# A change to a kernel

A Trainium2 kernel in Tile. Each change is traced through the code before it is run; then its result is given, and at the end why.

## The inputs

The reference program's inputs, by name, type and shape:

~~~text
x: float32 [16, 192, 32, 32]
L0_conv_ln_w: float32 [192]
L0_conv_ln_b: float32 [192]
L0_conv_w_up: float32 [192, 768]
L0_conv_b_up: float32 [768]
L0_conv_conv_k: float32 [384, 4]
L0_conv_conv_b: float32 [384]
L0_conv_w_q: float32 [384, 384]
L0_conv_w_k: float32 [384, 384]
L0_conv_w_i: float32 [1152, 12]
L0_conv_b_i: float32 [12]
L0_conv_w_f: float32 [1152, 12]
L0_conv_b_f: float32 [12]
L0_conv_skip: float32 [384]
L0_conv_mh_w: float32 [384]
L0_conv_mh_b: float32 [384]
L0_conv_w_down: float32 [384, 192]
L0_conv_b_down: float32 [192]
L0_conv_w_lin: float32 [192, 192]
L0_conv_b_lin: float32 [192]
L0_conv_conv2_w: float32 [192, 192, 3, 3]
L0_conv_conv2_b: float32 [192]
L0_conv_bn_g: float32 [192]
L0_conv_bn_b: float32 [192]
L1_conv_norm_w: float32 [192]
L1_conv_norm_b: float32 [192]
L1_conv_skip_scale: float32 [1]
L1_conv_in_proj_w: float32 [768, 192]
L1_conv_conv_w: float32 [384, 4]
L1_conv_conv_b: float32 [384]
L1_conv_x_proj_w: float32 [44, 384]
L1_conv_dt_proj_w: float32 [384, 12]
L1_conv_dt_proj_b: float32 [384]
L1_conv_A_log: float32 [384, 16]
L1_conv_D: float32 [384]
L1_conv_out_proj_w: float32 [192, 384]
L1_conv_proj_w: float32 [192, 192]
L1_conv_proj_b: float32 [192]
L2_conv_w: float32 [192, 1, 3, 3]
L2_conv_b: float32 [192]
L2_conv_gamma: float32 [192]
L2_conv_beta: float32 [192]
L3_conv_W_in: float32 [192, 768]
L3_conv_b_in: float32 [768]
L3_conv_conv_w: float32 [384, 1, 4, 4]
L3_conv_conv_b: float32 [384]
L3_conv_x_proj_w: float32 [4, 44, 384]
L3_conv_dt_proj_w: float32 [4, 384, 12]
L3_conv_dt_proj_b: float32 [4, 384]
L3_conv_A_log: float32 [4, 384, 16]
L3_conv_Ds: float32 [4, 384]
L3_conv_ln_g: float32 [384]
L3_conv_ln_b: float32 [384]
L3_conv_W_out: float32 [384, 192]
L3_conv_b_out: float32 [192]
L3_conv_dw_w: float32 [192, 1, 3, 3]
L3_conv_dw_b: float32 [192]
L3_conv_bn_g: float32 [192]
L3_conv_bn_b: float32 [192]
L3_conv_bn_mean: float32 [192]
L3_conv_bn_var: float32 [192]
L3_conv_pw_w: float32 [192, 192]
L3_conv_pw_b: float32 [192]
L3_conv_r_w: float32 [2, 192]
L3_conv_r_b: float32 [2]
~~~

## The kernel

This version passes the check below. Parts that the changes do not touch are left out, as marked.

~~~python
import math
import numpy as np
import concourse.bacc as bacc
import concourse.bass as bass
import concourse.tile as tile
from concourse import mybir
from concourse.bass_utils import run_bass_kernel_spmd
F32 = mybir.dt.float32
AF = mybir.ActivationFunctionType
ALU = mybir.AluOpType
AX = mybir.AxisListType
PSUM = bass.MemoryType.PSUM
DRAM = bass.MemoryType.DRAM
ADD, SUB, MUL, MAX, MIN, POW = ALU.add, ALU.subtract, ALU.mult, ALU.max, ALU.min, ALU.pow
C = 192
HP = 96
DI = 384
S = 1024
W = 32
NH, DH = 12, 32
NS, RK = 16, 12
XD = RK + 2 * NS
U = 512
NCH = U // 128
EPS = 1e-5
LNEXP = "natural_log_exp_and_others"
class Pack:
    def __init__(self, parts):
        self.parts, self.cols, self.at = parts, [], {}
    def add(self, name, a):
        a = np.asarray(a, np.float32)
        self.at[name] = (sum(c.shape[1] for c in self.cols), a.shape[1])
        self.cols.append(a)
    def vec(self, name, v):
# ... lines 35 to 38 left out
        self.add(name, v)
    def array(self):
        return np.ascontiguousarray(np.concatenate(self.cols, axis=1))
def shape_constants():
    k, k0 = Pack(128), Pack(128)
    k.add("ident", np.eye(128))
    k.add("ones384", np.full((128, 128), 1.0 / DI))
# ... lines 46 to 48 left out
    k.add("group", g)
    k.add("ones192", np.full((128, HP), 1.0 / C))
    s, t = np.arange(128)[:, None], np.arange(128)[None, :]
    k0.add("mask", np.where(s <= t, 0.0, -1e30))
# ... lines 53 to 55 left out
    k0.add("bd", bd.reshape(128, 132))
# ... lines 57 to 59 left out
    k0.add("sel", sel.reshape(128, 384))
    reset = np.ones((128, U))
    reset[:, ::128] = 0.0
    k0.add("reset", reset)
    k.add("eps", np.full((128, 1), EPS))
    k.add("one", np.ones((128, 1)))
    k.add("mhalf", np.full((128, 48), -0.5))
    return k, k0
def lay_out(a):
    p96, p128 = Pack(HP), Pack(128)
    for n in ("ln_w", "ln_b", "b_down", "b_lin", "conv2_b", "bn_g", "bn_b"):
        p96.vec("0" + n, a["L0_conv_" + n])
    for n in ("b_up", "conv_k", "conv_b", "skip", "mh_w", "mh_b"):
# ... lines 73 to 76 left out
    p128.add("0gates", gates)
    for n in ("norm_w", "norm_b", "proj_b"):
        p96.vec("1" + n, a["L1_conv_" + n])
    p96.add("1skip_scale", np.broadcast_to(a["L1_conv_skip_scale"].reshape(1, 1), (HP, 1)))
# ... lines 81 to 87 left out
    p96.add("3r_b", np.broadcast_to(a["L3_conv_r_b"].reshape(1, 2), (HP, 2)))
# ... lines 89 to 99 left out
    wif = np.zeros((3 * DI, 44), np.float32)
# ... lines 101 to 103 left out
    arrays = {
        "x": a["x"].reshape(-1, C, S),
# ... lines 106 to 124 left out
        "w3_x": in128(a["L3_conv_x_proj_w"].transpose(2, 0, 1).reshape(DI, 4 * XD)),
# ... lines 126 to 130 left out
    return arrays, p96.at, p128.at, const.at, const0.at
def halves(n=S, step=512):
    return [slice(i, i + step) for i in range(0, n, step)]
def finish(steps):
    for _ in steps:
        pass
class Side:
    def __init__(self):
        self.tasks, self.counts = [], {}
    def add(self, kind, steps, start, end):
        self.tasks.append([kind, steps, start, end, 0])
    def tick(self, now):
        for task in self.tasks:
            kind, steps, start, end, done = task
            if now < start:
                continue
            share = self.counts.get(kind, 24) * (now - start) / (end - start)
            while now >= end or task[4] < share:
                try:
                    next(steps)
                except StopIteration:
                    self.counts[kind] = task[4] + 1
                    task[0] = None
                    break
                task[4] += 1
# ... lines 156 to 161 stand in the diff
        self.carry_in, self.carry_out = carry_in, carry_out
        self.c, self.ready = {}, False
class Program:
    def __init__(self, tc, ins, out, at):
        self.tc, self.nc, self.ins, self.out = tc, tc.nc, ins, out
        self.at96, self.at128, self.atc, self.atc0 = at
        self.nb = ins["x"].shape[0]
    def v96(self, name, i=0, n=1):
        o = self.at96[name][0]
        return self.p96[:, o + i : o + i + n]
    def v128(self, name, i=0, n=1):
        o = self.at128[name][0]
        return self.p128[:, o + i : o + i + n]
    def k(self, name, parts=128):
        o, n = self.atc[name]
        return self.const[:parts, o : o + n]
    def k0(self, name, parts=128):
        o, n = self.atc0[name]
# ... lines 180 to 187 left out
    def pow_mhalf(self, v):
        p, n = v.shape
        self.nc.gpsimd.tensor_tensor(v, v, self.k("mhalf", p)[:, :n], POW)
    def run(self):
        tc, nc = self.tc, self.nc
        with tc.tile_pool(name="const", bufs=1) as cp, tc.tile_pool(name="scratch", bufs=1, space=DRAM) as dp:
# ... lines 194 to 196 left out
            self.y0 = dp.tile([self.nb, HP, 2, S], F32, name="y0")
            self.x2 = dp.tile([self.nb, HP, 2, S], F32, name="x2")
            self.y2 = dp.tile([self.nb, HP, 2, S], F32, name="y2")
            self.x3 = dp.tile([self.nb, HP, 2, S], F32, name="x3d")
            self.x1 = dp.tile([self.nb, HP, 2, S], F32, name="x1d")
            self.xf1 = dp.tile([self.nb, HP, 2, S], F32, name="xf1d")
            self.sz3 = dp.tile([2, 2, 128, 3, 512], F32, name="sz3")
# ... lines 204 to 208 left out
    def batch_norm(self, pool, g, b, into):
        nc = self.nc
        for m in range(2):
# ... lines 212 to 214 left out
            nc.vector.tensor_scalar(r, mv[:, 1:2], EPS, None, ADD)
            self.pow_mhalf(r)
            nc.vector.tensor_tensor(into[:, m, 0:1], r, self.v96(g, m), MUL)
            t = pool.tile([HP, 1], F32, name="bnt")
            nc.vector.tensor_tensor(t, mv[:, 0:1], into[:, m, 0:1], MUL)
            nc.vector.tensor_tensor(into[:, m, 1:2], self.v96(b, m), t, SUB)
    def group_norm(self, pool, psum, x):
# ... lines 222 to 224 left out
        for m in range(2):
            for i, h in enumerate(halves()):
                nc.vector.bn_stats(st[:, m, i], x[:, m, h])
            nc.vector.bn_aggr(mv[:, m], st[:, m].rearrange("p a b -> p (a b)"))
        ps = psum.tile([128, 512], F32, name="mm")
        nc.tensor.matmul(ps[:HP, :2], self.k("group", HP), mv[:, :, 0], start=True, stop=True)
        mean = pool.tile([HP, 2], F32, name="gnmean")
        nc.vector.tensor_copy(mean, ps[:HP, :2])
        d = pool.tile([HP, 2], F32, name="gnd")
        nc.vector.tensor_tensor(d, mv[:, :, 0], mean, SUB)
# ... lines 235 to 237 left out
        ps = psum.tile([128, 512], F32, name="mm")
        nc.tensor.matmul(ps[:HP, :2], self.k("group", HP), q, start=True, stop=True)
        r = pool.tile([HP, 2], F32, name="gnr")
        nc.vector.tensor_scalar(r, ps[:HP, :2], EPS, None, ADD)
        self.pow_mhalf(r)
        return mean, r, d
    def layer_norm(self, pool, psum, xs, outs, ones, p, n):
        nc = self.nc
        mean = psum.tile([128, 512], F32, name="mm")
        for i, x in enumerate(xs):
            nc.tensor.matmul(mean[:p, :n], ones, x, start=i == 0, stop=i == len(xs) - 1)
        for x, o in zip(xs, outs):
            nc.vector.tensor_tensor(o, x, mean[:p, :n], SUB)
        var = psum.tile([128, 512], F32, name="mm")
        for i, o in enumerate(outs):
            sq = pool.tile([128, 512], F32, name="lnsq", bufs=1)
            nc.scalar.activation(sq[:p, :n], o, AF.Square)
            nc.tensor.matmul(var[:p, :n], ones, sq[:p, :n], start=i == 0, stop=i == len(xs) - 1)
        r = pool.tile([128, 512], F32, name="lnr", bufs=1)
        nc.scalar.activation(r[:p, :n], var[:p, :n], AF.Ln, bias=self.k("eps", p))
        nc.scalar.activation(var[:p, :n], r[:p, :n], AF.Exp, scale=-0.5)
        for o in outs:
            nc.vector.tensor_tensor(o, o, var[:p, :n], MUL)
    def layer0(self):
        tc = self.tc
        with (
            tc.tile_pool(name="w0", bufs=1) as wp,
            tc.tile_pool(name="s0", bufs=2) as sp,
            tc.tile_pool(name="b0", bufs=2) as bp,
            tc.tile_pool(name="d0", bufs=3, space=DRAM) as dp,
            tc.tile_pool(name="ps0", bufs=2, space=PSUM) as psum,
# ... lines 269 to 292 stand in the diff
    def layer0_weights(self, wp, bp, psum):
        nc = self.nc
        self.const0 = self.load(wp, "const0", list(self.ins["const0"].shape))
        self.w_up = self.load(wp, "w0_up", [HP, 2, 2 * DI])
        self.w_q = self.load(wp, "w0_q", [128, 3, DI])
        self.w_k = self.load(wp, "w0_k", [128, 3, DI])
        self.w_if = self.load(wp, "w0_if", [128, 9, 44])
        self.w_lin = self.load(wp, "w0_lin", [HP, 2, C])
        self.w_down = self.load(wp, "w0_down", [128, 3, C])
        self.w_c2 = self.load(wp, "w0_conv2", [HP, 2, 9, C])
        self.b_up = wp.tile([128, 6], F32, name="b_up")
        ps = psum.tile([128, 512], F32, name="mm")
        for t in range(6):
            for m in range(2):
                nc.tensor.matmul(
                    ps[:, t : t + 1], self.w_up[:, m, t * 128 : (t + 1) * 128], self.v96("0ln_b", m),
                    start=m == 0, stop=m == 1,
                )
        nc.vector.tensor_tensor(self.b_up, ps[:, :6], self.v128("0b_up", 0, 6), ADD)
        for m in range(2):
            nc.vector.tensor_scalar(self.w_up[:, m], self.w_up[:, m], self.v96("0ln_w", m), None, MUL)
        self.w_g = wp.tile([128, 3, 44], F32, name="w_g")
        qt = bp.tile([128, 3, U], F32, name="q")[:, :, :DI]
        kt = bp.tile([128, 3, U], F32, name="k")[:, :, :DI]
        nc.sync.dma_start(qt, self.ins["w0_qt"])
        nc.sync.dma_start(kt, self.ins["w0_kt"])
        for c in range(3):
            ps = psum.tile([128, 512], F32, name="mm")
            for j, w in enumerate((qt, kt)):
                for t in range(3):
                    nc.tensor.matmul(
                        ps[:, :44], w[:, t, c * 128 : (c + 1) * 128], self.w_if[:, 3 * j + t],
                        start=j + t == 0, stop=j + t == 3,
                    )
            nc.vector.tensor_copy(self.w_g[:, c], ps[:, :44])
        self.v1, self.ypad = [], []
        for i in range(2):
            v1 = wp.tile([128, NH, DH + 1], F32, name=f"v1{i}")
            nc.vector.memset(v1, 1.0)
            yp = wp.tile([HP, 2, W + 2, W + 2], F32, name=f"ypad{i}")
            nc.gpsimd.memset(yp, 0.0)
            self.v1.append(v1)
            self.ypad.append(yp)
    def layer0_conv2(self, b, part, bp, psum):
# ... lines 337 to 343 stand in the diff
                nc.tensor.matmul(
                    ps[:HP], self.w_c2[:, k, t, m * HP : (m + 1) * HP],
                    yp[:, k, r0 : r0 + 16, t % 3 : t % 3 + W],
                    start=t + k == 0, stop=t + k == 9,
                )
            yield
        y = bp.tile([HP, 512], F32, name="y", bufs=1)
        nc.scalar.activation(y, ps[:HP], AF.Identity, bias=self.v96("0conv2_b", m))
        nc.vector.bn_stats(self.stats[:, m, 2 * b + i], y)
        nc.sync.dma_start(self.y0[b, :, m, i * 512 : (i + 1) * 512], y)
    def layer0_front(self, i, sp, bp, dp, psum):
        nc = self.nc
        b, u = divmod(i, S // U)
        first = u == 0
        carry = None if first else self.unit[i - 1]
        if first:
            x = self.image[b] = bp.tile([HP, 2, S], F32, name="x", bufs=1)
            nc.sync.dma_start(x, self.ins["x"][b].rearrange("(m p) t -> p m t", p=HP))
            yield
            mean, r, _ = self.group_norm(sp, psum, x)
            for m in range(2):
                nc.vector.tensor_scalar(x[:, m], x[:, m], mean[:, m : m + 1], r[:, m : m + 1], SUB, MUL)
            yield
        x = self.image[b]
        tok = slice(u * U, (u + 1) * U)
        xn = bp.tile([HP, 2, U], F32, name="xn", bufs=1)
        self.layer_norm(
            bp, psum, [x[:, m, tok] for m in range(2)], [xn[:, m] for m in range(2)],
            self.k("ones192", HP), HP, U,
        )
        yield
        xin = bp.tile([128, 3, U + 3], F32, name="xin")
        if first:
            nc.gpsimd.memset(xin[:, :, 0:3], 0.0)
        else:
            nc.gpsimd.tensor_copy(xin[:, :, 0:3], carry["xin"][:, :, U : U + 3])
        xact = bp.tile([128, 3, U], F32, name="xact")
        sz = bp.tile([128, 3, U], F32, name="sz")
        for t in range(6):
            ps = psum.tile([128, 512], F32, name="mm")
            for m in range(2):
                nc.tensor.matmul(ps, self.w_up[:, m, t * 128 : (t + 1) * 128], xn[:, m], start=m == 0, stop=m == 1)
            if t < 3:
                nc.scalar.activation(xin[:, t, 3:], ps, AF.Identity, bias=self.b_up[:, t : t + 1])
            else:
                nc.scalar.activation(sz[:, t - 3], ps, AF.Identity, bias=self.b_up[:, t : t + 1])
            yield
            if t < 3:
                cv = xact[:, t]
                nc.vector.tensor_scalar(
                    cv, xin[:, t, 0:U], self.v128("0conv_k", 4 * t), self.v128("0conv_b", t), MUL, ADD
                )
                for j in range(1, 4):
                    nc.vector.scalar_tensor_tensor(
                        cv, xin[:, t, j : j + U], self.v128("0conv_k", 4 * t + j), cv, MUL, ADD
                    )
        xl = bp.tile([HP, 2, U], F32, name="xl")
        for m in range(2):
            ps = psum.tile([128, 512], F32, name="mm")
            for k in range(2):
                nc.tensor.matmul(
                    ps[:HP], self.w_lin[:, k, m * HP : (m + 1) * HP], x[:, k, tok], start=k == 0, stop=k == 1
                )
            nc.scalar.activation(xl[:, m], ps[:HP], AF.Identity, bias=self.v96("0b_lin", m))
            yield
        for t in (xact, sz, xl):
            tc_ins = nc.scalar.activation(t, t, AF.Silu)
            self.tc.keep_in_program_order(tc_ins)
# ... lines 412 to 418 stand in the diff
                ps = psum.tile([128, 512], F32, name="mm")
                for k in range(3):
                    nc.tensor.matmul(
                        ps, w[:, k, t * 128 : (t + 1) * 128], xact[:, k], start=k == 0, stop=k == 2
                    )
                if name == "q":
                    nc.scalar.copy(o[:, t], ps)
                else:
                    nc.vector.tensor_scalar(o[:, t], ps, scale, None, MUL)
# ... lines 428 to 433 stand in the diff
        ps = psum.tile([128, 512], F32, name="mm")
        for t in range(3):
            nc.tensor.matmul(ps[:44], self.w_g[:, t], unit["xact"][:, t], start=t == 0, stop=False)
        for t in range(3):
            nc.tensor.matmul(ps[:44], self.w_if[:, 6 + t], unit["xin"][:, t, 3:], start=False, stop=t == 2)
        yield
        u = sp.tile([NH, U], F32, name="ug", bufs=1)
        nc.vector.tensor_scalar(u, ps[:NH], self.v128("0gates", 0)[:NH], None, ADD)
        f = sp.tile([NH, U], F32, name="fg", bufs=1)
        nc.vector.tensor_copy(f, ps[32:44])
        bf = self.v128("0gates", 1)[:NH]
        a = sp.tile([NH, U], F32, name="ag", bufs=1)
        nc.scalar.activation(a, f, AF.Abs, bias=bf)
        nc.scalar.activation(a, a, AF.Exp, scale=-1.0)
        nc.scalar.activation(a, a, AF.Ln, bias=self.k("one", NH))
        nc.vector.tensor_scalar(f, f, bf, 0.0, ADD, MIN)
        nc.vector.tensor_tensor(f, f, a, SUB)
        yield
        m = sp.tile([NH, U + 1], F32, name="mg", bufs=1)
        if carry is None:
# ... lines 454 to 456 left out
        nc.vector.tensor_tensor_scan(m[:, 1:], f, u, m[:, 0:1], ADD, MAX)
        unit["m"] = sp.tile([NH, 1], F32, name="mend")
        nc.vector.tensor_copy(unit["m"], m[:, U : U + 1])
        s = sp.tile([NH, U], F32, name="sg", bufs=1)
        nc.vector.tensor_tensor_scan(s, self.k0("reset", NH), f, 0.0, MUL, ADD)
        nc.vector.tensor_tensor(u, u, s, SUB)
        a = sp.tile([NH, U], F32, name="ag", bufs=1)
        nc.vector.tensor_tensor(a, s, m[:, 1:], SUB)
        unit["u"] = u
        unit["row"] = dp.tile([NH, U], F32, name="row")
        nc.sync.dma_start(unit["row"], a)
        yield
        w = unit["w"] = sp.tile([NH, NCH, 128], F32, name="wg", bufs=1)
        nc.vector.tensor_tensor(
            w, a.rearrange("p (c t) -> p c t", c=NCH),
            m[:, 0:U:128][:, :, None].to_broadcast([NH, NCH, 128]), ADD,
        )
        nc.scalar.activation(w, w, AF.Exp)
        yield
    def layer0_decays(self, unit, sp, psum):
        nc = self.nc
        ps = psum.tile([128, 512], F32, name="mm")
        u, w = unit["u"].rearrange("p (c t) -> p c t", c=NCH), unit["w"]
        for c in range(NCH):
            for j, t in enumerate((u, w)):
                o = (2 * c + j) * NH
                nc.tensor.transpose(ps[:, o : o + NH], t[:, c], self.k("ident", NH)[:, :NH])
        n = 2 * NCH * NH
        for t in range(3):
            nc.tensor.matmul(
                ps[:, n + t * NCH : n + (t + 1) * NCH], self.k0("sel", NH)[:, t * 128 : (t + 1) * 128], w[:, :, 127],
                start=True, stop=True,
            )
        uw = unit["uw"] = sp.tile([128, NCH, 2, NH], F32, name="uw")
# ... lines 491 to 633 stand in the diff
            t = wp.tile([65, 512], F32, name=f"dbl{i}")
            self.nc.vector.memset(t, 1.0)
            self.dbl.append(t)
    def scan_prep(self, u, dbl, xc, xt, new, w_x, w_dt, bp, dp, psum):
        nc = self.nc
        seen = xc.rearrange("p t (h w) -> p t w h" if u.colmajor else "p t (h w) -> p t h w", w=W)
        seen = seen[:, :, 16 * u.half : 16 * u.half + 16, :]
        ident = self.k("ident")
        ps = psum.tile([128, 512], F32, name="mm")
        for t in range(3):
            nc.tensor.matmul(ps[:XD], w_x[t], seen[:, t], start=t == 0, stop=t == 2)
        nc.scalar.copy(dbl[:XD], ps[:XD])
        u.row = dp.tile([NS, 512], F32, name="row")
        nc.sync.dma_start(u.row, dbl[RK + NS : XD])
        yield
        ps = psum.tile([128, 512], F32, name="mm")
        for c in range(4):
            nc.tensor.transpose(
                ps[:, c * XD : (c + 1) * XD], dbl[:XD, c * 128 : (c + 1) * 128], ident[:XD, :XD]
# ... lines 653 to 659 left out
        for t in range(3):
            ps = psum.tile([128, 512], F32, name="mm")
            nc.tensor.matmul(ps, w_dt[:, t * 128 : (t + 1) * 128], dbl, start=True, stop=True)
            e = bp.tile([128, 512], F32, name="sp", bufs=1)
            nc.scalar.activation(e, ps, AF.Abs)
            nc.scalar.activation(e, e, AF.Exp, scale=-1.0)
            nc.scalar.activation(e, e, AF.Ln, bias=self.k("one"))
            nc.vector.scalar_tensor_tensor(u.dt[:, t], ps, 0.0, e, MAX, ADD)
            yield
        u.ut = bp.tile([128, 4, DI], F32, name="ut")
        flat, xflat = u.ut.rearrange("p c d -> p (c d)"), xt.rearrange("p c d -> p (c d)")
        for j in range(3):
            o = slice(j * 512, (j + 1) * 512)
            if new:
                rows = xc[:, :, 512 * u.half : 512 * u.half + 512]
                ps = psum.tile([128, 512], F32, name="mm")
                for i in range(4):
                    c, t = divmod(4 * j + i, 3)
                    nc.tensor.transpose(ps[:, i * 128 : (i + 1) * 128], rows[:, t, c * 128 : (c + 1) * 128], ident)
                nc.scalar.copy(xflat[:, o], ps)
            ps = psum.tile([128, 512], F32, name="mm")
            for i in range(4):
                c, t = divmod(4 * j + i, 3)
                nc.tensor.transpose(ps[:, i * 128 : (i + 1) * 128], u.dt[:, t, c * 128 : (c + 1) * 128], ident)
# ... lines 684 to 686 left out
    def scan_run(self, units, side, bp, psum):
        nc = self.nc
        ident = self.k("ident")
        steps = [(u, n) for u in units for n in range(NS)]
        xbt, xb, da, h = {}, {}, {}, {}
        last = []
        def in_order(ins):
            if last:
                self.tc.add_manual_dep(
                    ins.ins, last.pop(), mybir.DependencyInfo(mybir.DependencyClass.NoSync, mybir.DependencyReason.DATA)
                )
            last.append(ins.ins.name)
        def times_b(i):
# ... lines 700 to 703 left out
            t = xbt[i] = bp.tile([128, 4, DI], F32, name="xbt")
            for c in range(4):
# ... lines 706 to 708 left out
                else:
                    nc.scalar.activation(t[:, c], u.ut[:, c], AF.Copy, scale=b)
            c_n = u.c[n] = bp.tile([128, 512], F32, name="cb", bufs=3)
            nc.sync.dma_start(c_n, u.row[n : n + 1, :].partition_broadcast(128))
        def decay(i, t):
# ... lines 714 to 717 left out
            nc.scalar.activation(da[i, t], u.dt[:, t], AF.Exp, scale=u.neg_a(t, n))
        def turn(i, t):
# ... lines 720 to 722 left out
            for c in range(4):
                in_order(nc.tensor.transpose(
                    xb[i, t][:, c * 128 : (c + 1) * 128], xbt[i][:, c, t * 128 : (t + 1) * 128], ident
                ))
        def scan(i, t):
            u, n = steps[i]
            first = u.carry_in is None
            if t == 0:
                h[i] = bp.tile([128, 3, 512], F32, name="h", bufs=4)
            hv, dv, xv = h[i][:, t], da.pop((i, t)), xb.pop((i, t))
            if u.rev:
                hv, dv, xv = hv[:, ::-1], dv[:, ::-1], xv[:, ::-1]
            nc.vector.tensor_tensor_scan(hv, dv, xv, 0.0 if first else u.carry_in[:, n, t : t + 1], MUL, ADD)
        def times_c(i):
            u, n = steps[i]
            if u.carry_out is not None:
                end = 0 if u.rev else 511
                nc.gpsimd.tensor_copy(u.carry_out[:, n], h[i][:, :, end])
            nc.gpsimd.tensor_tensor(h[i], h[i], u.c.pop(n)[:, None, :].to_broadcast([128, 3, 512]), MUL)
        def total(i, part):
# ... lines 743 to 745 left out
            if n == 0 and part == 0:
                u.y = psum.tile([128, 12, 128], F32, name="y", bufs=1)
            for j in range(4 * part, 4 * part + 4):
                c, t = divmod(j, 3)
                in_order(nc.tensor.matmul(
                    u.y[:, j], h[i][:, t, c * 128 : (c + 1) * 128], ident, is_transpose=True,
                    start=n == 0 and j % 4 == 0, stop=n == NS - 1, skip_group_check=True,
                ))
            if part == 2:
                h.pop(i)
                if n == NS - 1:
                    u.finish(u.y.rearrange("p a b -> p (a b)"))
# ... lines 758 to 762 left out
        for i in range(len(steps)):
            side.tick(i)
            for t in range(3):
# ... lines 766 to 769 left out
                side.tick(i + 0.3 * (t + 1))
# ... lines 771 to 775 left out
        side.close()
    def untranspose(self, y, t, psum):
        ps = psum.tile([128, 512], F32, name="mm")
        for c in range(4):
            self.nc.tensor.transpose(
                ps[:, c * 128 : (c + 1) * 128], y[:, c, t * 128 : (t + 1) * 128], self.k("ident")
            )
        return ps
    def layer12(self):
        tc = self.tc
        with (
            tc.tile_pool(name="w1", bufs=1) as wp,
            tc.tile_pool(name="s1", bufs=2) as sp,
            tc.tile_pool(name="b1", bufs=2) as bp,
            tc.tile_pool(name="d1", bufs=3, space=DRAM) as dp,
            tc.tile_pool(name="ps1", bufs=2, space=PSUM) as psum,
        ):
            self.layer1_weights(wp, psum)
            self.stats = wp.tile([HP, 2, 2 * self.nb, 6], F32, name="stats")
            self.image = {b: {} for b in range(self.nb)}
            side, units = Side(), []
            w_x = [self.w_x[:, t] for t in range(3)]
            def prep(u):
                xt = bp.tile([128, 4, DI], F32, name="xtok", bufs=1)
                xc = self.image[u.b]["xc"]
                yield from self.scan_prep(u, self.dbl[u.half], xc, xt, True, w_x, self.w_dt, bp, dp, psum)
            carry = [wp.tile([128, NS, 3], F32, name=f"carry{i}") for i in range(2)]
            for b in range(self.nb):
                for half in range(2):
# ... lines 805 to 807 left out
                    u.finish = lambda y, u=u: self.layer1_sum(u, y, bp)
                    units.append(u)
            for b in range(self.nb):
                at = 2 * NS * b
                if b:
                    side.add("gate", self.layer1_gated(units[2 * b - 1], bp, psum), at + 2, at + 4)
                    side.add("out", self.layer1_out(b - 1, bp, psum), at + 4, at + 6)
                side.add("prep", prep(units[2 * b + 1]), at + 1, at + 13)
                side.add("silu", self.layer1_gate(b, bp, psum), at + 6, at + 12)
                if b:
                    side.add("tail", self.layer12_tail(b - 1, sp, bp, psum), at + 6, at + 17)
                if b + 1 < self.nb:
                    side.add("front", self.layer1_front(b + 1, sp, bp, psum), at + 13, at + 26)
                side.add("gate", self.layer1_gated(units[2 * b], bp, psum), at + 18, at + 22)
                if b + 1 < self.nb:
                    side.add("prep", prep(units[2 * b + 2]), at + 26, at + 30)
            finish(self.layer1_front(0, sp, bp, psum))
            finish(prep(units[0]))
            self.scan_run(units, side, bp, psum)
            finish(self.layer1_gated(units[-1], bp, psum))
            finish(self.layer1_out(self.nb - 1, bp, psum))
            finish(self.layer12_tail(self.nb - 1, sp, bp, psum))
            self.batch_norm(sp, "2gamma", "2beta", self.bn2)
    def layer1_sum(self, u, y, bp):
        t = u.y = bp.tile([128, 4, DI], F32, name="ysum", bufs=1)
        self.nc.scalar.copy(t.rearrange("p c d -> p (c d)"), y)
    def layer1_gated(self, u, bp, psum):
        nc = self.nc
        im = self.image[u.b]
        h = slice(512 * u.half, 512 * u.half + 512)
        for t in range(3):
            ps = self.untranspose(u.y, t, psum)
            o = bp.tile([128, 512], F32, name="o")
            nc.vector.scalar_tensor_tensor(o, im["xc"][:, t, h], self.v128("1D", t), ps, MUL, ADD)
            nc.gpsimd.tensor_tensor(im["sz"][:, t, h], im["sz"][:, t, h], o, MUL)
            yield
    def diagonal(self, pool, name, vec, p, cols, bufs=None):
        t = pool.tile([p, cols, p], F32, name=name, bufs=bufs)
        self.nc.gpsimd.tensor_tensor(
            t, self.k("ident", p)[:, None, :p].to_broadcast([p, cols, p]), vec[:, :, None].to_broadcast([p, cols, p]), MUL
        )
        return t
    def fold_norm(self, wp, psum, w, m_tiles, bias_in, bias, wname, bname, name):
# ... lines 851 to 853 left out
        ps = psum.tile([128, 512], F32, name="mm")
        for i in range(m_tiles):
            for m in range(2):
                nc.tensor.matmul(
                    ps[:p, i : i + 1], w[:, m, i * p : (i + 1) * p], self.v96(bname, m), start=m == 0, stop=m == 1
                )
        if bias is None:
            nc.vector.tensor_copy(t, ps[:p, :m_tiles])
        else:
            nc.vector.tensor_tensor(t, ps[:p, :m_tiles], bias, ADD)
# ... lines 864 to 866 left out
    def layer1_weights(self, wp, psum):
# ... lines 868 to 883 left out
        self.xin = wp.tile([128, 3 + S], F32, name="xin")
# ... lines 885 to 888 left out
    def layer1_front(self, b, sp, bp, psum):
# ... lines 890 to 897 left out
                ps = psum.tile([128, 512], F32, name="mm")
# ... lines 899 to 905 left out
        mean, r, _ = self.group_norm(sp, psum, x)
# ... lines 907 to 918 left out
        xin = self.xin
        for t in range(3):
            for h in halves():
                ps = psum.tile([128, 512], F32, name="mm")
# ... lines 923 to 931 left out
                ps = psum.tile([128, 512], F32, name="mm")
# ... lines 933 to 946 left out
    def layer1_gate(self, b, bp, psum):
# ... lines 948 to 950 left out
        sz = bp.tile([128, 3, S], F32, name="sz", bufs=1)
# ... lines 952 to 954 left out
                ps = psum.tile([128, 512], F32, name="mm")
# ... lines 956 to 963 left out
    def layer1_out(self, b, bp, psum):
        nc = self.nc
        sz = self.image[b].pop("sz")
# ... lines 967 to 971 left out
                ps = psum.tile([128, 512], F32, name="mm")
# ... lines 973 to 980 left out
    def layer12_tail(self, b, sp, bp, psum):
        nc = self.nc
        x = self.image.pop(b)["xt"]
        for h in halves():
# ... lines 985 to 990 left out
            for m in range(2):
                o.append(bp.tile([128, 512], F32, name="o"))
                nc.sync.dma_start(o[m][:HP], self.x1[b, :, m, h])
            for m in range(2):
                ps = psum.tile([128, 512], F32, name="mm")
# ... lines 996 to 1007 left out
        mean, r, _ = self.group_norm(sp, psum, x)
# ... lines 1009 to 1016 left out
                ps = psum.tile([128, 512], F32, name="mm")
# ... lines 1018 to 1032 left out
    def layer3(self):
        tc = self.tc
        with (
            tc.tile_pool(name="w3", bufs=1) as wp,
            tc.tile_pool(name="s3", bufs=2) as sp,
            tc.tile_pool(name="b3", bufs=2) as bp,
            tc.tile_pool(name="d3", bufs=3, space=DRAM) as dp,
            tc.tile_pool(name="ps3", bufs=2, space=PSUM) as psum,
        ):
# ... lines 1042 to 1044 left out
            side, units = Side(), []
# ... lines 1046 to 1079 left out
            for b in range(self.nb):
                at = 8 * NS * b
# ... lines 1082 to 1124 left out
    def layer3_weights(self, wp, bp, dp):
# ... lines 1126 to 1153 left out
        self.xin = wp.tile([128, W + 3, W + 3], F32, name="xin3")
# ... lines 1155 to 1157 left out
    def layer3_front(self, b, sp, bp, psum):
# ... lines 1159 to 1167 left out
                ps = psum.tile([128, 512], F32, name="mm")[:HP]
# ... lines 1169 to 1171 left out
        mean, r, d = self.group_norm(sp, psum, x)
# ... lines 1173 to 1188 left out
                ps = psum.tile([128, 512], F32, name="mm")
# ... lines 1190 to 1196 left out
                ps = psum.tile([128, 512], F32, name="mm")
# ... lines 1198 to 1205 left out
        for i in range(2):
            sz = bp.tile([128, 3, 512], F32, name="tmp", bufs=1)
            for t in range(3):
                ps = psum.tile([128, 512], F32, name="mm")
# ... lines 1210 to 1220 left out
        xin = self.xin
        for t in range(3):
            for i in range(2):
                ps = psum.tile([128, 512], F32, name="mm")
# ... lines 1225 to 1236 left out
                ps = psum.tile([128, 512], F32, name="mm")
# ... lines 1238 to 1254 left out
        self.image[b] = {"wts": wts, "xc": xc}
    def layer3_tail(self, b, bp, psum):
# ... lines 1257 to 1259 left out
        for i, h in enumerate(halves()):
            sz = bp.tile([128, 3, 512], F32, name="tmp", bufs=1)
# ... lines 1262 to 1276 left out
                ps = psum.tile([128, 512], F32, name="mm")
# ... lines 1278 to 1286 left out
        ps = psum.tile([128, 512], F32, name="mm")
# ... lines 1288 to 1317 left out
~~~

## The check

Each version is built for the chip and then run in the instruction-level simulator with its race detector on. The run must end, and the outputs must be finite and agree with the reference within bounds. A version can fail by a data race, a semaphore race, a deadlock, NaN or inf, wrong values, a read of memory that it has not written, or a refusal by the build. The simulator fills memory that was never written with NaN and refuses most reads of bytes that still belong to an earlier tile. Tile gives a tile its slot at its first write; tiles of one tag take their slots in the order in which the code first writes them, while other ready work may be reordered; a deadlock over slots is found when the kernel is built. The race detector takes semaphore waits and drains, with what follows from them, as order. Queue order serves between TensorE's matmuls and transposes, except in the row-tile case below; on another engine it does not order a compute instruction's write after an earlier compute instruction's read, whatever the distance. It also counts as data races, when nothing orders them, two engines on one PSUM bank and 32-partition quadrant, reads included; two matmuls from different row tiles of one tiling mode into one bank and quadrant; and two Pool instructions in which different Q7 cores both read or both write the same 16 partitions, the cores being counted from each operand's start partition. A wait on an engine's compute instruction covers its earlier compute instructions. Most reads of SBUF or PSUM bytes last written under another tensor's name are refused, padding included.

## Change 1, to the kernel above

~~~diff
--- before.py
+++ after.py
@@ -156,6 +156,10 @@
         self.tasks = [t for t in self.tasks if t[0] is not None]
     def close(self):
         self.tick(float("inf"))
+class Chunk:
+    def __init__(self, unit, c, g):
+        self.unit, self.c, self.g = unit, c, g
+        self.tok = slice(c * 128, c * 128 + 128)
 class Unit:
     def __init__(self, b, half, colmajor, rev, carry_in, carry_out):
         self.b, self.half, self.colmajor, self.rev = b, half, colmajor, rev
@@ -269,24 +273,24 @@
         ):
             self.layer0_weights(wp, bp, psum)
             self.stats = wp.tile([HP, 2, 2 * self.nb, 6], F32, name="stats")
-            n = self.nb * S // U
-            self.unit = {}
-            self.image = {}
+            self.unit, self.image = {}, {}
+            n = self.nb * S // 128
+            side = Side()
+            for i in range(1, self.nb * S // U):
+                side.add("front", self.layer0_front(i, sp, bp, dp, psum), NCH * i - 3.9, NCH * i - 1.2)
+            for b in range(self.nb - 1):
+                for j in range(4):
+                    at = 8 * b + 9.2 + 1.9 * j
+                    side.add("conv", self.layer0_conv2(b, j, bp, psum), at, at + 1.9)
             finish(self.layer0_front(0, sp, bp, dp, psum))
-            side, yields = Side(), 20
-            for i in range(n):
-                b, u = divmod(i, S // U)
-                if i + 1 < n:
-                    side.add("front", self.layer0_front(i + 1, sp, bp, dp, psum), i, i + 0.95)
-                if b > 0:
-                    for j in range(2):
-                        side.add("conv", self.layer0_conv2(b - 1, 2 * u + j, bp, psum), i + 0.5 * j, i + 0.5 * j + 0.5)
-                done = 0
-                for _ in self.layer0_back(i, sp, bp, psum):
-                    done += 1
-                    side.tick(i + min(done / yields, 1.0))
-                yields = done
-                side.tick(i + 1)
+            self.layer0_decays(self.unit[0], sp, psum)
+            chunks = {0: Chunk(self.unit[0], 0, 0)}
+            self.layer0_weigh(chunks[0], bp)
+            finish(self.layer0_scores(chunks[0], bp, psum))
+            for g in range(n + 2):
+                for j, _ in enumerate(self.layer0_step(g, n, chunks, sp, bp, psum)):
+                    side.tick(g + j / 8)
+            side.close()
             for u in range(4):
                 finish(self.layer0_conv2(self.nb - 1, u, bp, psum))
             self.batch_norm(sp, "0bn_g", "0bn_b", self.bn0)
@@ -337,7 +341,7 @@
         nc = self.nc
         yp = self.ypad[b % 2]
         m, i = divmod(part, 2)
-        ps = psum.tile([128, 512], F32, name="mm")
+        ps = psum.tile([128, 512], F32, name="conv", bufs=1)
         for t in range(9):
             for k in range(2):
                 r0 = 16 * i + t // 3
@@ -412,7 +416,7 @@
         self.tc.keep_in_program_order(nc.scalar.preload_act_table_set(LNEXP))
         yield
         nc.gpsimd.tensor_tensor(xl, xl, x[:, :, tok], ADD)
-        unit = {"xin": xin, "sz": sz, "xact": xact, "xl": xl}
+        unit = {"i": i, "xin": xin, "xact": xact, "xl": xl}
         for w, name, scale in ((self.w_q, "q", 1.0), (self.w_k, "k", DH**-0.5)):
             o = unit[name] = bp.tile([128, 3, U], F32, name=name)
             for t in range(3):
@@ -428,6 +432,15 @@
                 yield
             if name == "q":
                 yield from self.layer0_gates(unit, carry, sp, dp, psum)
+        for t in range(3):
+            nc.scalar.activation(
+                xact[:, t], xact[:, t], AF.Identity, bias=self.v128("0mh_b", t), scale=self.v128("0skip", t)
+            )
+        nc.gpsimd.tensor_tensor(xact, xact, sz, MUL)
+        yield
+        for t in range(3):
+            nc.scalar.activation(sz[:, t], sz[:, t], AF.Copy, scale=self.v128("0mh_w", t))
+        unit |= {"xs": xact, "sw": sz}
         self.unit[i] = unit
     def layer0_gates(self, unit, carry, sp, dp, psum):
         nc = self.nc
@@ -491,143 +504,158 @@
         nc.vector.tensor_copy(uw, ps[:, :n].rearrange("p (c j h) -> p c j h", c=NCH, j=2))
         dec = unit["dec"] = sp.tile([128, 3, NCH], F32, name="dec")
         nc.vector.tensor_copy(dec, ps[:, n : n + 3 * NCH].rearrange("p (g c) -> p g c", g=3))
-    def layer0_weigh(self, c, unit, bp):
-        nc = self.nc
-        e = bp.tile([128, NH, 128], F32, name="e")
-        nc.sync.dma_start(e, unit["row"][:, c * 128 : (c + 1) * 128].partition_broadcast(128))
+    def layer0_weigh(self, k, bp):
+        nc = self.nc
+        e = k.e = bp.tile([128, NH, 128], F32, name="e")
+        nc.sync.dma_start(e, k.unit["row"][:, k.tok].partition_broadcast(128))
         nc.gpsimd.tensor_tensor(e, e, self.k0("mask")[:, None, :].to_broadcast([128, NH, 128]), ADD)
-        nc.gpsimd.tensor_tensor(e, e, unit["uw"][:, c, 0][:, :, None].to_broadcast([128, NH, 128]), ADD)
+        nc.gpsimd.tensor_tensor(e, e, k.unit["uw"][:, k.c, 0][:, :, None].to_broadcast([128, NH, 128]), ADD)
         nc.scalar.activation(e, e, AF.Exp)
-        return e
-    def layer0_back(self, i, sp, bp, psum):
-        nc = self.nc
-        b, u = divmod(i, S // U)
-        unit = self.unit[i]
-        xact, sz, xl = unit["xact"], unit["sz"], unit["xl"]
-        state = None if u == 0 else self.unit.pop(i - 1)["state"]
-        self.layer0_decays(unit, sp, psum)
-        yield
-        hs = bp.tile([128, NCH, NH, DH], F32, name="hs", bufs=1)
-        e = [self.layer0_weigh(0, unit, bp)]
-        for c in range(NCH):
-            if c + 1 < NCH:
-                e.append(self.layer0_weigh(c + 1, unit, bp))
-            state = yield from self.layer0_chunk(u * NCH + c, c, unit, e[c], state, hs, sp, bp, psum)
-        unit["state"] = state
-        hv = hs.rearrange("p c h d -> p (c h) d")
-        n = NCH * NH
-        mean = sp.tile([128, n], F32, name="mhm")
-        nc.vector.tensor_reduce(mean, hv, AX.X, ADD)
-        nc.vector.tensor_scalar(mean, mean, 1.0 / DH, None, MUL)
-        nc.gpsimd.tensor_tensor(hv, hv, mean[:, :, None].to_broadcast([128, n, DH]), SUB)
-        sq = bp.tile([128, NH, 128], F32, name="e").rearrange("p h (c d) -> p (h c) d", d=DH)
-        nc.scalar.activation(sq, hv, AF.Square)
-        var = sp.tile([128, n], F32, name="mhv")
-        nc.vector.tensor_reduce(var, sq, AX.X, ADD)
-        nc.vector.tensor_scalar(var, var, 1.0 / DH, EPS, MUL, ADD)
-        self.pow_mhalf(var)
-        nc.gpsimd.tensor_tensor(hv, hv, var[:, :, None].to_broadcast([128, n, DH]), MUL)
-        yield
-        ht = bp.tile([128, 3, U], F32, name="ht", bufs=1)
-        for t in range(3):
-            ps = psum.tile([128, 512], F32, name="mm")
-            for c in range(NCH):
-                nc.tensor.transpose(
-                    ps[:, c * 128 : (c + 1) * 128],
-                    hs[:, c, 4 * t : 4 * t + 4].rearrange("p h d -> p (h d)"), self.k("ident"),
-                )
-            nc.scalar.activation(
-                ht[:, t], ps, AF.Identity, bias=self.v128("0mh_b", t), scale=self.v128("0mh_w", t)
-            )
-            nc.vector.scalar_tensor_tensor(ht[:, t], xact[:, t], self.v128("0skip", t), ht[:, t], MUL, ADD)
-            nc.gpsimd.tensor_tensor(ht[:, t], ht[:, t], sz[:, t], MUL)
-            yield
-        yp = self.ypad[b % 2]
-        rows = U // W
-        for m in range(2):
-            ps = psum.tile([128, 512], F32, name="mm")
-            for k in range(3):
-                nc.tensor.matmul(
-                    ps[:HP], self.w_down[:, k, m * HP : (m + 1) * HP], ht[:, k], start=k == 0, stop=k == 2
-                )
-            nc.vector.scalar_tensor_tensor(
-                yp[:, m, 1 + rows * u : 1 + rows * (u + 1), 1 : 1 + W],
-                ps[:HP].rearrange("p (a b) -> p a b", b=W), self.v96("0b_down", m),
-                xl[:, m].rearrange("p (a b) -> p a b", b=W), ADD, ADD,
-            )
-            yield
-    def layer0_chunk(self, n, c, g, e, state, hs, sp, bp, psum):
-        nc = self.nc
-        q, k_, xin = g["q"], g["k"], g["xin"]
-        ch = slice(c * 128, (c + 1) * 128)
-        v1 = self.v1[n % 2]
-        ev = e.rearrange("p (i j) t -> p j i t", j=4)
-        ss = [psum.tile([128, 3, 128], F32, name="s", bufs=4) for _ in range(4)]
+    def layer0_scores(self, k, bp, psum):
+        nc = self.nc
+        q, k_, xin = k.unit["q"], k.unit["k"], k.unit["xin"]
+        k.s = [psum.tile([128, 3, 128], F32, name="s", bufs=4) for _ in range(4)]
         for i in range(3):
             for j in range(4):
                 part = slice(32 * j, 32 * j + 32)
-                nc.tensor.matmul(ss[j][:, i], k_[part, i, ch], q[part, i, ch], start=True, stop=True)
-        yield
-        kt = bp.tile([128, DI], F32, name="kt")
+                nc.tensor.matmul(k.s[j][:, i], k_[part, i, k.tok], q[part, i, k.tok], start=True, stop=True)
+        yield
+        k.kt = bp.tile([128, DI], F32, name="kt")
         ps = psum.tile([128, 512], F32, name="mm")
         for t in range(3):
-            nc.tensor.transpose(ps[:, t * 128 : (t + 1) * 128], k_[:, t, ch], self.k("ident"))
-        nc.scalar.copy(kt, ps[:, :DI])
+            nc.tensor.transpose(ps[:, t * 128 : (t + 1) * 128], k_[:, t, k.tok], self.k("ident"))
+        nc.vector.tensor_copy(k.kt, ps[:, :DI])
+        k.v = self.v1[k.g % 2]
         ps = psum.tile([128, 512], F32, name="mm")
         for t in range(3):
             nc.tensor.transpose(
-                ps[:, t * 128 : (t + 1) * 128], xin[:, t, 3 + c * 128 : 3 + (c + 1) * 128], self.k("ident")
-            )
-        nc.scalar.copy(v1[:, :, :DH], ps[:, :DI].rearrange("p (h d) -> p h d", h=NH))
-        p = []
-        for j in range(4):
-            p.append(bp.tile([128, 3, 128], F32, name="p", bufs=3))
-            nc.vector.tensor_tensor(p[j], ss[j], ev[:, j], MUL)
-        yield
-        if state is not None:
-            it = psum.tile([128, 512], F32, name="it", bufs=1)
-            for i in range(3):
-                nc.tensor.matmul(it[:, i * 132 : (i + 1) * 132], q[:, i, ch], state[:, i], start=True, stop=True)
-        yield
-        num = psum.tile([128, NH, DH + 1], F32, name="num", bufs=1)
-        for j in range(4):
-            for i in range(3):
-                nc.tensor.matmul(num[:, 4 * i + j], p[j][:, i], v1[:, 4 * i + j], start=True, stop=True)
-        yield
-        h = bp.tile([128, NH, DH + 1], F32, name="h")
-        if state is None:
-            nc.vector.tensor_copy(h, num)
-        else:
-            nc.vector.tensor_tensor(
-                h, it[:, :396].rearrange("p (h d) -> p h d", h=NH),
-                g["uw"][:, c, 1][:, :, None].to_broadcast([128, NH, DH + 1]), MUL,
-            )
-            nc.vector.tensor_tensor(h, h, num, ADD)
-        den = sp.tile([128, NH], F32, name="den")
-        nc.vector.scalar_tensor_tensor(den, h[:, :, DH], -1.0, h[:, :, DH], MUL, MAX)
-        nc.vector.tensor_scalar(den, den, 1.0, None, MAX)
-        nc.vector.reciprocal(den, den)
-        nc.gpsimd.tensor_tensor(hs[:, c], h[:, :, :DH], den[:, :, None].to_broadcast([128, NH, DH]), MUL)
-        vr = bp.tile([128, NH, DH + 1], F32, name="vr")
-        nc.gpsimd.tensor_tensor(vr, v1, e[:, :, 127][:, :, None].to_broadcast([128, NH, DH + 1]), MUL)
+                ps[:, t * 128 : (t + 1) * 128], xin[:, t, 3 + k.tok.start : 3 + k.tok.stop], self.k("ident")
+            )
+        nc.scalar.copy(k.v[:, :, :DH], ps[:, :DI].rearrange("p (h d) -> p h d", h=NH))
+        yield
+    def layer0_step(self, g, n, chunks, sp, bp, psum):
+        nc = self.nc
+        k, new = chunks.get(g), None
+        yield
+        if k:
+            ev = k.e.rearrange("p (i j) t -> p j i t", j=4)
+            p = []
+            for j in range(4):
+                p.append(bp.tile([128, 3, 128], F32, name="p", bufs=3))
+                nc.vector.tensor_tensor(p[j], k.s[j], ev[:, j], MUL)
+            vr = bp.tile([128, NH, DH + 1], F32, name="vr", bufs=1)
+            nc.gpsimd.tensor_tensor(vr, k.v, k.e[:, :, 127][:, :, None].to_broadcast([128, NH, DH + 1]), MUL)
+            if g + 1 < n:
+                i, c = divmod(g + 1, NCH)
+                new = chunks[g + 1] = Chunk(self.unit[i], c, g + 1)
+                if c == 0:
+                    self.layer0_decays(new.unit, sp, psum)
+                self.layer0_weigh(new, bp)
+            yield
+            it = None
+            if g % (S // 128):
+                it = psum.tile([128, 512], F32, name="mm")
+                for i in range(3):
+                    nc.tensor.matmul(
+                        it[:, i * 132 : (i + 1) * 132], k.unit["q"][:, i, k.tok], chunks[g - 1].state[:, i],
+                        start=True, stop=True,
+                    )
+                h = bp.tile([128, NH, DH + 1], F32, name="h")
+                nc.vector.tensor_tensor(
+                    h, it[:, :396].rearrange("p (h d) -> p h d", h=NH),
+                    k.unit["uw"][:, k.c, 1][:, :, None].to_broadcast([128, NH, DH + 1]), MUL,
+                )
+            num = psum.tile([128, NH, DH + 1], F32, name="num", bufs=1)
+            for j in range(4):
+                for i in range(3):
+                    nc.tensor.matmul(num[:, 4 * i + j], p[j][:, i], k.v[:, 4 * i + j], start=True, stop=True)
+            if it is None:
+                h = bp.tile([128, NH, DH + 1], F32, name="h")
+                nc.vector.tensor_copy(h, num)
+            else:
+                nc.vector.tensor_tensor(h, h, num, ADD)
+            yield
+            self.layer0_state(k, vr, chunks.get(g - 1) if g % (S // 128) else None, bp, psum)
+            yield
+        if new:
+            yield from self.layer0_scores(new, bp, psum)
+        if g - 1 in chunks:
+            self.layer0_output(chunks[g - 1], bp, psum)
+            yield
+        if k:
+            self.layer0_norm(k, h, sp, bp)
+            yield
+        last = chunks.pop(g - 2, None)
+        if last and last.c == NCH - 1:
+            self.layer0_down(last.unit, psum)
+        yield
+    def layer0_state(self, k, vr, last, bp, psum):
+        nc = self.nc
         ps = psum.tile([128, 512], F32, name="mm")
         for i in range(3):
             nc.tensor.matmul(
-                ps[:, i * 132 : (i + 1) * 132], kt[:, i * 128 : (i + 1) * 128],
+                ps[:, i * 132 : (i + 1) * 132], k.kt[:, i * 128 : (i + 1) * 128],
                 vr[:, 4 * i : 4 * i + 4].rearrange("p j d -> p (j d)"), start=True, stop=True,
             )
-        new = bp.tile([128, 3, 132], F32, name="state")
+        new = k.state = bp.tile([128, 3, 132], F32, name="state")
         nc.vector.tensor_tensor(
             new, ps[:, :396].rearrange("p (i d) -> p i d", i=3),
             self.k0("bd")[:, None, :].to_broadcast([128, 3, 132]), MUL,
         )
-        if state is not None:
+        if last is not None:
             for i in range(3):
                 nc.vector.scalar_tensor_tensor(
-                    new[:, i], state[:, i], g["dec"][:, i, c : c + 1], new[:, i], MUL, ADD
-                )
-        yield
-        return new
+                    new[:, i], last.state[:, i], k.unit["dec"][:, i, k.c : k.c + 1], new[:, i], MUL, ADD
+                )
+    def layer0_norm(self, k, h, sp, bp):
+        nc = self.nc
+        x = h[:, :, :DH]
+        mean = sp.tile([128, NH], F32, name="mhm")
+        nc.vector.tensor_reduce(mean, x, AX.X, ADD)
+        nc.vector.tensor_scalar(mean, mean, 1.0 / DH, None, MUL)
+        hs = k.hs = bp.tile([128, NH, DH], F32, name="hs")
+        nc.gpsimd.tensor_tensor(hs, x, mean[:, :, None].to_broadcast([128, NH, DH]), SUB)
+        sq = bp.tile([128, NH, DH], F32, name="sq", bufs=1)
+        nc.scalar.activation(sq, hs, AF.Square)
+        d = sp.tile([128, NH], F32, name="den")
+        nc.vector.tensor_tensor(d, h[:, :, DH], h[:, :, DH], MUL)
+        nc.vector.tensor_scalar(d, d, 1.0, EPS, MAX, MUL)
+        var = sp.tile([128, NH], F32, name="mhv")
+        nc.vector.tensor_reduce(var, sq, AX.X, ADD)
+        nc.vector.scalar_tensor_tensor(var, var, 1.0 / DH, d, MUL, ADD)
+        nc.scalar.activation(var, var, AF.Ln)
+        nc.scalar.activation(var, var, AF.Exp, scale=-0.5)
+        nc.gpsimd.tensor_tensor(hs, hs, var[:, :, None].to_broadcast([128, NH, DH]), MUL)
+    def layer0_output(self, k, bp, psum):
+        nc = self.nc
+        if k.c == 0:
+            k.unit["ht"] = bp.tile([128, 3, U], F32, name="ht", bufs=1)
+        ht = k.unit["ht"][:, :, k.tok]
+        ps = psum.tile([128, 512], F32, name="mm")
+        for t in range(3):
+            nc.tensor.transpose(
+                ps[:, t * 128 : (t + 1) * 128], k.hs[:, 4 * t : 4 * t + 4].rearrange("p h d -> p (h d)"), self.k("ident")
+            )
+        nc.vector.tensor_tensor(
+            ht, k.unit["sw"][:, :, k.tok], ps[:, :DI].rearrange("p (t n) -> p t n", t=3), MUL
+        )
+        nc.gpsimd.tensor_tensor(ht, ht, k.unit["xs"][:, :, k.tok], ADD)
+    def layer0_down(self, unit, psum):
+        nc = self.nc
+        b, u = divmod(unit["i"], S // U)
+        yp = self.ypad[b % 2]
+        rows = U // W
+        for m in range(2):
+            ps = psum.tile([128, 512], F32, name="mm")
+            for k in range(3):
+                nc.tensor.matmul(
+                    ps[:HP], self.w_down[:, k, m * HP : (m + 1) * HP], unit["ht"][:, k], start=k == 0, stop=k == 2
+                )
+            nc.vector.scalar_tensor_tensor(
+                yp[:, m, 1 + rows * u : 1 + rows * (u + 1), 1 : 1 + W],
+                ps[:HP].rearrange("p (a b) -> p a b", b=W), self.v96("0b_down", m),
+                unit["xl"][:, m].rearrange("p (a b) -> p a b", b=W), ADD, ADD,
+            )
     def scan_operands(self, wp):
         self.dbl = []
         for i in range(2):
~~~

### Trace

1. The hunks in diff order.
 - `Chunk` class: host object with `unit, c, g, tok`.
 - `layer0`: all fronts and convs become tasks of one `Side`. Front `i` runs over `NCH*i - 3.9` to `NCH*i - 1.2`, and `n + 2` chunk steps tick by eighths.
 - `layer0_conv2`: PSUM tag `mm` becomes `conv`, bufs=1.
 - `layer0_front`: the unit dict loses `sz`; after k, `xact` becomes skip·xact + mh_b times `sz` in place, and `sz` is scaled by mh_w; stored as `xs`, `sw`.
 - `layer0_weigh`, `layer0_scores`: per-chunk `e`, `s`, `kt`, `v1`; the kt copy moves to VectorE.
 - `layer0_step`: products `p`, `vr`, next chunk, `it` (now tag `mm`), `num`, `h`; then state, scores, output, norm, down.
 - `layer0_state`, `layer0_norm`, `layer0_output`, `layer0_down`: tags `state`, `hs` (now per chunk), `sq`, `ht` (bufs=1), the `xl` read, `ypad` write.

2. PSUM banks. `mm` 2, `s` 4, `conv` 1 and `num` 1 (12·33·4 = 1584 bytes, one bank) make 8. The old set was `mm` 2, `s` 4, `it` 1, `num` 1, also 8. It fits the eight 2 KiB banks of the Trainium skill's PSUM page.

3. Operands. `h` from `it` has one PSUM input; `h + num` has one; `layer0_output` has `sw` in SBUF and one PSUM input; `layer0_down` has one PSUM input with SBUF `xl`. The Pool instructions in `layer0_norm`, `layer0_output` and the new front tail touch SBUF only. All are legal.

4. Arithmetic of the norm. The old code divided by den = max(|h|,1), then normalised with EPS. The new one computes max(h²,1)·EPS plus the variance of undivided h, then the power -0.5 by Ln and Exp. Scaling the numerator by den and the variance with its EPS by den² gives the same quotient. The order of skip, mh_b and sz also agrees: ht = sw·hs + (skip·x + mh_b)·sz. Nothing wrong here.

5. Is a unit there when needed? Chunk 4 is made in step 3 with `self.unit[1]`. Front 1 ends at 2.8, and tick 2.875 drains it. Unit 1 exists.

6. Is `p` with bufs=3 and four tiles a block? `p[3]` waits for the three matmuls on `p[0]`, which need only `k.v` and `num`. `num` frees when the preceding step's `h` is formed. No cycle there.

7. Slots across units. In `bp` (bufs=2) the tags `xin`, `xact`, `sz`, `xl`, `q`, `k` hold units 0 and 1; unit 2 takes unit 0's slot. This assumes at least two images, since `n` and the task range come from `self.nb`. Last readers of unit 0 (chunks 0 to 3): `q` in step 3; `xs` and `sw` in `layer0_output(chunks[3])`, step 4; `xl` and `ht` in `layer0_down`, where `chunks.pop(g - 2)` yields chunk 3 only at g=5, at the end of that step.

8. When does front 2 write? Front 1 yields 1 (norm) + 6 + 2 + 1 + 3 (q) + 4 (gates) + 3 (k) + 1 = 21, so `counts["front"]` = 22, assuming no yield in the left-out lines 454 to 456. Front 2's share is 22·(now − 4.1)/2.7. A full step yields nine times: start, products, num, state, two of scores, output, norm, end, hence ticks g + 0/8 to g + 8/8. Front 2's nexts: 4.125 → 1 (x), 4.25 → 2 (group norm), 4.375 → 3 (layer norm), 4.5 → 4 (t=0), 4.625 → 5, 4.75 → 6, 4.875 → 7 (t=3), 5.0 → 8, 5.125 → 9 (t=5), 5.25 → 10 (`xl` m=0), 5.375 → 11 (`xl` m=1).

9. `xact` first: unit 2's convolution for t=0 comes at 4.625, before `layer0_output(chunks[3])` just ahead of tick 4.75. It waits for unit 0's slot. The convolution holds no `mm` tile, since `xin` is already filled by ScalarE, and the output step does not need unit 2's `xact`. Tile can issue the ready output work ahead. `sz` of unit 2 is first written at 4.875, after the output. Both close.

10. Now `xl`. At 5.25 the matmuls of m=0 fill an `mm` tile, and `nc.scalar.activation(xl[:, m], ps[:HP], ...)` is its only reader. That write is unit 2's first into `xl`, so it needs unit 0's slot, freed only after `unit["xl"][:, m]` is read in `layer0_down(units 0)` at the end of step 5. Until then this `mm` slot stays taken.

11. What follows in `mm` order? After tick 5.25 comes `layer0_state`, one `mm` tile, freed by its VectorE multiply. Tick 5.375 then gives `xl` m=1, whose matmuls take the second `mm` slot, and whose activation writes the same unslotted `xl` tile. Both `mm` slots now wait on unit 0's `xl`. Next in the tag are the two transposes of `layer0_scores` for chunk 6, then front 2's q tiles, `layer0_output(chunks[4])`, and only then the two tiles of `layer0_down`. Tiles of one tag are first written in code order, so the down matmuls cannot jump ahead, and no slot would be free if they did.

12. Could reordering help? Holding back m=0 is not open, since the later `mm` tiles come behind it in the tag. The cycle is: `xl` write ← unit 0's `xl` release ← `layer0_down` ← an `mm` slot ← `xl` write. It does not depend on timing, as it follows from program order alone. A yield or two more in an unseen line would move the `xl` writes by about 0.1 to 0.2, still short of 5.875.

13. `ht` for the same step: bufs=1, and chunk 4's output writes the new `ht` before `layer0_down` reads the old one. The output's `mm` tile is held meanwhile, leaving one slot for the front and down tiles. By itself that could drain, so it merely tightens the same place.

14. Semaphores and races: Tile makes every wait here and no manual dependency was dropped in layer 0. `conv` has its own bank. The in-place `xact` work comes after its q, k and gate reads under tracked dependencies.

15. Weighing. Operands, banks and arithmetic hold. The certain fault, given two or more images, is the slot cycle between `mm` and `xl` in step 5, found when the kernel is built, ahead of any run. The forecast is a deadlock.

Verdict before the run: it deadlocks (chance of passing: 7 in 100).

### Result

The version deadlocked.

~~~text
DeadlockException: Deadlock detected!
Tile x_2046 (needed by I-2047, InstDMACopy from kernel.py::365) is waiting for a slot of tag 'x' (without tag= or offset=, a tile's tag is its name) of pool 'b0' (bufs=1); all of that tag's slots are held by x_910.
Tile xin_1511 (needed by I-1512, InstTensorCopy from kernel.py::383) is waiting for a slot of tag 'xin' (without tag= or offset=, a tile's tag is its name) of pool 'b0' (bufs=2); all of that tag's slots are held by xin_425, xin_999.
Tile xl_1107 (needed by I-1111, InstActivation from kernel.py::411) is waiting for a slot of tag 'xl' (without tag= or offset=, a tile's tag is its name) of pool 'b0' (bufs=2); all of that tag's slots are held by xl_244, xl_514.
Tile mm_1146 (needed by I-1147, InstMatmult from kernel.py::526) is waiting for a slot of tag 'mm' (without tag= or offset=, a tile's tag is its name) of pool 'ps0' (bufs=2); all of that tag's slots are held by mm_1108, mm_1121.
Tile p_1219 (needed by I-1220, InstTensorTensor from kernel.py::545) is waiting for a slot of tag 'p' (without tag= or offset=, a tile's tag is its name) of pool 'b0' (bufs=3); all of that tag's slots are held by p_1213, p_1215, p_1217.
Tile s_1285 (needed by I-1289, InstMatmult from kernel.py::521) is waiting for a slot of tag 's' (without tag= or offset=, a tile's tag is its name) of pool 'ps0' (bufs=4); all of that tag's slots are held by s_1128, s_1282, s_1283, s_1284.
If the tiles on a line above must be live at the same time, raise bufs= for their tag or give some of them another tag.
  line 1342, in kernel: with tile.TileContext(nc) as tc:
~~~

## Trying a fix

Steps 10 to 12 found it: xl_1107 waits on xl_244 and xl_514, with mm_1108 and mm_1121 held ahead of mm_1146. The repair must emit `layer0_down` before front 2's `xl` write; the start of the same step also precedes `layer0_conv2` reading unit 1's rows.

~~~diff
--- before.py
+++ after.py
@@ -537,4 +537,7 @@
         nc = self.nc
         k, new = chunks.get(g), None
+        last = chunks.pop(g - 2, None)
+        if last and last.c == NCH - 1:
+            self.layer0_down(last.unit, psum)
         yield
         if k:
@@ -586,8 +589,4 @@
             self.layer0_norm(k, h, sp, bp)
             yield
-        last = chunks.pop(g - 2, None)
-        if last and last.c == NCH - 1:
-            self.layer0_down(last.unit, psum)
-        yield
     def layer0_state(self, k, vr, last, bp, psum):
         nc = self.nc
~~~

Unit 0 releases `xl` and `ht` before tick 5.0, ahead of front 2's `xl` at 5.25 and chunk 4's output. Unit 1's rows reach `ypad` before tick 9.25; formerly tap 6, emitted at 9.75, read row 17 before its write. A full step now yields eight times, and unit 1 still exists by step 3. No tile is added. The remaining risk is another `mm` cycle or a fault behind the build. Chance of passing: 82 in 100.

The patched version passed the check.

The run confirms that the build orders all instructions and that the outputs agree; it was not on a chip. The patch cures the slot fault. It gives up one yield a step. No run tested the `ypad` order alone: the failing version never reached the simulator. Moving `layer0_down` is not the only possible repair of the cycle, as "must" in the try suggests: a third `xl` slot is another, which was not run and would leave the `ypad` order as it was.

## Why change 1 failed

The rule that decides the case stands in the text of the check: tiles of one tag are first written in code order. An evacuation that waits for a slot therefore stops every later tile of its PSUM tag once both slots are held, `layer0_down` among them.

Before the change `layer0_back` ended with its own down matmuls, ahead of the next unit's back, and of the fronts only front `i + 1` ran beside unit `i`. Two `xl` slots sufficed.

A second rule concerns values: a read that stands earlier in program order than a write gets the old bytes, and the write waits for it. Tile makes no tap of `layer0_conv2` wait for rows written later in the code.

On a chip. The build stops while the instructions are being ordered, so no program exists and nothing reaches a chip.

The trace in hindsight. The forecast was right; steps 10 and 11 decided it.

Step 12 is false in "would move the `xl` writes by about 0.1 to 0.2". With a count of 23 both writes stay at 5.25 and 5.375; with 24 both come 0.125 earlier, at 5.125 and 5.25. Its conclusion, that they precede `layer0_down`, holds.

Three smaller slips change nothing in the forecast. Step 1's "all fronts and convs" leaves out front 0 and the last image's four convs, which `finish` runs outside the `Side`. Step 5 dates the end of front 1 too late: at the default count of 24 it gives its 21st yield at tick 2.375 and ends at tick 2.5, not 2.875. Step 11 puts front 2's q tiles before `layer0_output(chunks[4])`; by step 8's ticks only the first is issued before it, at 5.625, and the other two come at 5.75 and 5.875, still ahead of the failing version's `layer0_down`.

Step 8 assumed no yield in the left-out lines; the ids fit its ticks. Step 7's condition of two or more images is settled: the message names a third `xl` tile.

The trace did not compare the start of `layer0_conv2` at 9.2 with the `ypad` write of unit 1 at the end of step 9. By the code that would have given wrong values; the patched version writes first.

Step 13's second place, the wait on the single `ht` buffer for a `layer0_down` that comes later in the code, is absent from the patched version: `layer0_down` now precedes chunk 4's output. That it could drain alone is not run.

To carry over. When prefetched work is spread over a pipelined loop, list for each double-buffered tile the last reader of the unit two back. Where both use one PSUM tag, check that this reader's own PSUM tiles precede, in tag order, those whose evacuation writes the new tile, or that the waiting evacuations cannot hold every slot of the tag. Check also that each read in a side task is issued after the code that writes what it reads; the task itself may start earlier.
